# A change to a kernel

A Trainium2 kernel in Tile for eight cores. Each change is traced through the code before it is run; then its result is given, and at the end why.

## The inputs

From the reference program:

~~~python
kernel_name = 'mk_adj_preln_d4_adj_r2_2ba728'
~~~

The reference program's inputs, by name, type and shape, before any split over the cores:

~~~text
x: bfloat16 [4096, 128]
adj: bfloat16 [4096, 4096]
L0_gnn_W_in: bfloat16 [128, 128]
L0_gnn_W_out: bfloat16 [128, 128]
L1_gnn_W: bfloat16 [128, 128]
L1_gnn_b: bfloat16 [128]
L2_gnn_W: bfloat16 [128, 128]
L2_gnn_b: bfloat16 [128]
L3_gnn_W: bfloat16 [128, 128]
L3_gnn_b: bfloat16 [128]
~~~

## The kernel

This version passes the check below.

~~~python
from concourse import bass, mybir
from concourse.masks import make_identity
BF = mybir.dt.bfloat16
F32 = mybir.dt.float32
ACT = mybir.ActivationFunctionType
ALU = mybir.AluOpType
EPS = 1e-5
NC_ = 8
T = 4
def input_shard_spec():
    rows = ("core_a", "core_b", "hbm")
    return {"adj": (rows, None), "x": (rows, None)}
def kernel(tc, ins, outs):
    nc = tc.nc
    out = outs[0]
    groups = [list(range(NC_))]
    with (
        tc.sbuf_pool(name="sb", bufs=1) as sb,
        tc.sbuf_pool(name="wk", bufs=4) as wk,
        tc.psum_pool(name="ps", bufs=2) as ps,
        tc.psum_pool(name="pz", bufs=1) as pz,
        tc.tile_pool(name="dr", bufs=1, space=bass.MemoryType.DRAM) as dr,
        tc.manual_schedule(
            engines={
                mybir.EngineType.PE, mybir.EngineType.SP, mybir.EngineType.Pool,
                mybir.EngineType.DVE, mybir.EngineType.Activation,
            }
        ),
    ):
        tab = sb.tile([128, 1], F32, name="tab")
        nc.vector.memset(tab[:], 0.0)
        tab2 = sb.tile([128, 1], BF, name="tab2")
        nc.scalar.activation(tab[:], tab[:], ACT.Silu)
        x_bf = sb.tile([128, T, 128], BF, name="x_bf")
        nc.sync.dma_start(
            out=x_bf[:].rearrange("p (h s) f -> p h s f", h=2),
            in_=ins["x"][:, :].rearrange("(h p s) f -> p h s f", h=2, s=2),
        )
        w0 = sb.tile([128, 256], BF, name="w0")
        nc.scalar.dma_start(out=w0[:, 0:128], in_=ins["L0_gnn_W_in"][:, :])
        nc.scalar.dma_start(out=w0[:, 128:256], in_=ins["L0_gnn_W_out"][:, :])
        a = []
        for h in range(2):
            for cg in range(2):
                tiles = []
                for t in range(T):
                    t_ = sb.tile([128, 4, 256], BF, name=f"a{h}{cg}_{t}")
                    nc.sync.dma_start(
                        out=t_[:],
                        in_=ins["adj"][:, :].rearrange(
                            "(i p s) (c h j) -> i s h p c j", i=2, s=2, c=NC_, h=2
                        )[t // 2, t % 2, h, :, 4 * cg : 4 * cg + 4, :],
                    )
                    tiles.append(t_)
                a.append(tiles)
        warm = sb.tile([128, 512], BF, name="warm")
        nc.vector.memset(warm[:], 0.0)
        wps = pz.tile([128, 512], F32, name="wps", tag="z3")
        for k in range(6):
            nc.tensor.matmul(wps[:], warm[:, 0:128], warm[:], start=True, stop=True)
        idf = sb.tile([128, 128], F32, name="idf")
        make_identity(nc, idf[:])
        idb = sb.tile([128, 128], BF, name="idb")
        nc.vector.tensor_copy(idb[:], idf[:])
        e0 = sb.tile([128, 128], BF, name="e0")
        nc.vector.memset(e0[:], 0.0)
        nc.vector.memset(e0[0:1, :], 1.0)
        epsc = sb.tile([128, 1], F32, name="epsc")
        nc.vector.memset(epsc[:], EPS)
        mhalf = sb.tile([128, T], F32, name="mhalf")
        nc.vector.memset(mhalf[:], -0.5)
        xh = [sb.tile([128, 2, 128], F32, name=f"x{h}") for h in range(2)]
        xt = [xh[t // 2][:, t % 2, :] for t in range(T)]
        degp1_all = sb.tile([128, T], F32, name="degp1")
        degp1 = [degp1_all[:, t : t + 1] for t in range(T)]
        at_01 = [[sb.tile([128, 4, 128, 2], BF, name=f"at{g}_{t}") for t in range(2)] for g in range(4)]
        at_23 = [sb.tile([128, 4, 2, 128, 2], BF, name=f"at{g}_23") for g in range(4)]
        def at_pairs(g, t):
            return at_01[g][t][:] if t < 2 else at_23[g][:, :, t - 2]
        def at(c, jq, iq):
            return at_pairs(2 * (jq // 2) + c // 4, iq)[:, c % 4, :, jq % 2]
        SETS = [[(0, 3), (1, 0), (1, 1), (1, 2), (1, 3)], [(2, 0), (2, 2), (2, 3)]]
        BLK = SETS[0] + SETS[1]
        blk = [sb.tile([128, 4, len(u), 4, 32], F32, name=f"blk{k}") for k, u in enumerate(SETS)]
        stg = [sb.tile([128, 4, len(u), 4, 32], F32, name=f"stg{k}") for k, u in enumerate(SETS)]
        def place(g, t):
            return [(k, u.index((g, t))) for k, u in enumerate(SETS) if (g, t) in u][0]
        def pairs(g, t):
            return a[g][t][:].rearrange("p c j -> p (c j)").bitcast(F32)
        def block_transposes(g, t):
            k, n = place(g, t)
            nc.vector.transpose(blk[k][:, :, n], pairs(g, t).rearrange("p (c a s) -> p a c s", c=4, a=4))
        def block_move(engine, k, b, a_):
            o, i = (
                t_[k][32 * p : 32 * p + 32, q].rearrange("p u c r -> p (u c r)") for t_, p, q in ((stg, a_, b), (blk, b, a_))
            )
            if engine is nc.vector:
                o, i = o.bitcast(BF), i.bitcast(BF)
            engine.tensor_copy(out=o, in_=i)
        def block_order(g, t, copy):
            k, n = place(g, t)
            copy(at_pairs(g, t).rearrange("p c (b r) v -> p b c (r v)", b=4), stg[k][:, :, n].bitcast(BF))
        def at_piece(c, jq, h, q0, n):
            g = 2 * (jq // 2) + c // 4
            if h == 1:
                return [(slice(0, 2), at_23[g][:, c % 4, :, q0 : q0 + n, jq % 2])]
            return [(t, at_01[g][t][:, c % 4, q0 : q0 + n, jq % 2]) for t in range(2)]
        def rstd(var, n, name, dp1=None):
            ve = wk.tile([128, n], F32, name=name + "v")
            if dp1 is None:
                nc.vector.tensor_scalar(ve[:], var, EPS, None, ALU.add)
            else:
                nc.vector.scalar_tensor_tensor(ve[:], var, EPS, dp1, ALU.add, ALU.mult)
            rs = wk.tile([128, n], F32, name=name)
            nc.gpsimd.tensor_tensor(rs[:], ve[:], mhalf[:, 0:n], ALU.pow)
            return rs
        def layernorm(src, dst, dp1=None):
            st = wk.tile([128, 6], F32, name="st")
            nc.vector.bn_stats(st[:], src)
            mv = wk.tile([128, 2], F32, name="mv")
            nc.vector.bn_aggr(mv[:], st[:])
            rs = rstd(mv[:, 1:2], 1, "rs", dp1)
            tmp = wk.tile([128, 128], F32, name="lt")
            nc.vector.tensor_scalar(tmp[:], src, mv[:, 0:1], 0.0, ALU.subtract, ALU.max)
            nc.gpsimd.tensor_scalar(dst[:], tmp[:], rs[:], 1.0, ALU.mult, ALU.mult)
        def transposes(g, t, copy=True):
            a32 = pairs(g, t).rearrange("p (c q) -> p c q", c=4)
            tr = ps.tile([128, 4, 128], F32, name="tr", tag="tr")
            for c in range(4):
                nc.tensor.transpose(tr[:, c, :], a32[:, c, :], idf[:])
            late = lambda: nc.vector.tensor_copy(at_pairs(g, t).rearrange("p c i v -> p c (i v)").bitcast(F32), tr[:])
            return late() if copy else late
        gi = sb.tile([128, T, 130], BF, name="gi")
        go = [sb.tile([128, 2, 130], BF, name=f"go{k}") for k in range(2)]
        for t_ in [gi] + go:
            nc.vector.memset(t_[:, :, 128:130], 1.0)
        st0 = sb.tile([128, T, 6], F32, name="st0")
        mv0 = sb.tile([128, T, 2], F32, name="mv0")
        for k in range(T):
            nc.vector.bn_stats(st0[:, k, :], x_bf[:, k, :])
        for k in range(T):
            nc.vector.bn_aggr(mv0[:, k, :], st0[:, k, :])
        rs0 = rstd(mv0[:, :, 1], T, "rs0")
        h0 = sb.tile([128, T, 128], BF, name="h0")
        for k in range(T):
            nc.vector.tensor_scalar(h0[:, k, :], x_bf[:, k, :], mv0[:, k, 0:1], 0.0, ALU.subtract, ALU.max)
        transposes(0, 0)
        h0t_ps = [
            pz.tile([128, 2, 128], BF, name="h0t_ps0", tag="z0"), ps.tile([128, 2, 128], BF, name="h0t_ps1", tag="tr")
        ]
        h0t = [sb.tile([128, 2, 128], BF, name=f"h0t{k}") for k in range(2)]
        for k in range(2):
            for t in range(2):
                nc.tensor.transpose(h0t_ps[k][:, t, :], h0[:, 2 * k + t, :], idb[:])
            (nc.scalar.copy, nc.vector.tensor_copy)[k](h0t[k][:], h0t_ps[k][:])
        def times_w0(k, g_ps, lo):
            for t in range(2):
                nc.tensor.matmul(g_ps[:, t, :], h0t[k][:, t, :], w0[:, lo : lo + 128], start=True, stop=True)
        go_ps = [pz.tile([128, 2, 128], F32, name=f"go_ps{k}", tag=f"z{1 + k}") for k in range(2)]
        gi_ps = pz.tile([128, T, 128], F32, name="gi_ps", tag="z3")
        late = transposes(0, 1, copy=False)
        for k in range(2):
            times_w0(k, go_ps[k], 128)
        for t in range(2):
            nc.scalar.activation(go[0][:, t, 0:128], go_ps[0][:, t, :], ACT.Copy, scale=rs0[:, t : t + 1])
        nc.vector.tensor_tensor(
            go[1][:, :, 0:128], go_ps[1][:], rs0[:, 2:4].unsqueeze(2).broadcast_to([128, 2, 128]), ALU.mult
        )
        late()
        transposes(0, 2)
        for k in range(2):
            times_w0(k, gi_ps[:, 2 * k : 2 * k + 2, :], 0)
        for t in range(T):
            nc.gpsimd.tensor_copy(xt[t], x_bf[:, t, :])
        gall = sb.tile([128, NC_, T, 130], BF, name="gall")
        pmsg = [sb.tile([128, NC_, 2, 130], BF, name=f"pmsg{h}") for h in range(2)]
        pall = [sb.tile([128, NC_, 2, 130], BF, name=f"pall{h}") for h in range(2)]
        hall = [[sb.tile([128, NC_, 128], BF, name=f"h{l}_{t}") for t in range(T)] for l in range(4)]
        hown = [[sb.tile([128, 128], BF, name=f"o{l}_{t}") for t in range(T)] for l in range(4)]
        PIECES = ((0, 0, 64), (0, 64, 64), (1, 0, 64), (1, 64, 32), (1, 96, 32))
        fin = [
            t_[:].rearrange("p c t f -> p (c t f)")[:, 0 : NC_ * 256].rearrange("p (c s f) -> p c s f", c=NC_, s=2)
            for t_ in pall + [gall]
        ] + [sb.tile([128, NC_, 2, 128], BF, name=f"fin{k}")[:] for k in range(3, len(PIECES))]
        fpc = [sb.tile([128, 2, 128], BF, name=f"fpc{k}") for k in range(len(PIECES))]
        nc.gpsimd.memset(pmsg[1][:, :, :, 129:130], 0.0)
        shared = [gall[:], pall[0][:], pall[1][:]] + fin[3:] + [t_[:] for l in hall for t_ in l]
        with tc.collective(replica_groups=groups, shared_outs=shared, sems=24) as cc:
            sems = list(cc.sems)
            def gather(dst, src):
                s = sems.pop()
                inc = cc.remote_dma_broadcast_einops(dst, src, remote_sem=s, repeat="R p f -> S p R f")
                cc.wait_inc(s, inc, acquire=[dst])
            def exchange(dst, src):
                s = sems.pop()
                d, r = (t_[:].rearrange("p c a b -> p c (a b)") for t_ in (dst, src))
                inc = cc.remote_dma_broadcast_einops(d, r, remote_sem=s, rearrange="R P S F -> S P R F")
                cc.wait_inc(s, inc, acquire=[dst[:]])
            def partials(g, ks, tags, between=lambda t: None):
                h = g // 2
                pp = [(ps if tag[0] in "tp" else pz).tile([128, 2, 129], F32, name=f"p{tag}", tag=tag) for tag in tags]
                def mm(k, p, t, s):
                    a4 = a[g][t][:, k].rearrange("p (q s) -> p q s", s=2)
                    nc.tensor.matmul(
                        p[:, s, :], a4[:, :, s], go[t // 2][:, t % 2, 0:129], start=(t == 0), stop=(t == T - 1)
                    )
                for t in range(T):
                    between(t)
                    for k, p in zip(ks, pp):
                        mm(k, p, t, 0)
                for k, p in zip(ks, pp):
                    for t in range(T):
                        mm(k, p, t, 1)
                    nc.scalar.copy(pmsg[h][:, 4 * (g % 2) + k, :, 0:129], p[:])
            acc = []
            pending = []
            def tick():
                for p in list(pending):
                    p[0] -= 1
                    if p[0] <= 0:
                        pending.remove(p)
                        p[1]()
            def flush():
                while pending:
                    pending.sort(key=lambda p: p[0])
                    pending.pop(0)[1]()
            def start_steps(steps):
                for after, emit in steps:
                    if after == 0:
                        emit()
                    else:
                        pending.append([after, emit])
            def norm_steps(t0, iq, l, dis=True):
                st = wk.tile([128, 6], F32, name="st")
                mv = wk.tile([128, 2], F32, name="mv")
                ve = wk.tile([128, 1], F32, name="ve")
                rs = wk.tile([128, 1], F32, name="rs")
                tmp = wk.tile([128, 128], F32, name="lt")
                dst = hown[l][iq]
                def var_rstd():
                    if dis:
                        nc.vector.scalar_tensor_tensor(ve[:], mv[:, 1:2], EPS, degp1[iq], ALU.add, ALU.mult)
                    else:
                        nc.vector.tensor_scalar(ve[:], mv[:, 1:2], EPS, None, ALU.add)
                    nc.gpsimd.tensor_tensor(rs[:], ve[:], mhalf[:, 0:1], ALU.pow)
                def last():
                    nc.gpsimd.tensor_scalar(dst[:], tmp[:], rs[:], 1.0, ALU.mult, ALU.mult)
                    gather(hall[l][iq][:], dst[:])
                return [
                    (t0, lambda: nc.vector.bn_stats(st[:], xt[iq])),
                    (t0 + 5, lambda: nc.vector.bn_aggr(mv[:], st[:])),
                    (t0 + 8, var_rstd),
                    (t0 + 9, lambda: nc.vector.tensor_scalar(
                        tmp[:], xt[iq], mv[:, 0:1], 0.0, ALU.subtract, ALU.max)),
                    (t0 + 13, last),
                ]
            def a_gi(t, groups, first, last):
                n = 0
                for g in groups:
                    for c in range(4 * (g % 2), 4 * (g % 2) + 4):
                        for v in range(2):
                            jq = 2 * (g // 2) + v
                            nc.tensor.matmul(
                                acc[t][:], at(c, jq, t), gall[:, c, jq, 0:129],
                                start=(first and n == 0), stop=(last and n == 8 * len(groups) - 1),
                            )
                            n += 1
                            tick()
            def deg_step(dm, dg):
                return lambda: nc.vector.scalar_tensor_tensor(dm[:], dg[:], 0.0, dg[:], ALU.is_le, ALU.max)
            def col_sum(h):
                sps = ps.tile([128, 2, 130], F32, name="sps", tag="tr")
                for r in range(NC_):
                    nc.tensor.matmul(
                        sps[:].rearrange("p t f -> p (t f)"), idb[:], pall[h][:, r, :, :].rearrange("p t f -> p (t f)"),
                        start=(r == 0), stop=(r == NC_ - 1),
                    )
                    tick()
                    tick()
                return sps
            def col_ops(h, sps):
                dg = wk.tile([128, 2], F32, name="cdg")
                dm = wk.tile([128, 2], F32, name="cdm")
                def update(t):
                    k = t % 2
                    nc.vector.scalar_tensor_tensor(
                        xt[t], sps[:, k, 0:128], dm[:, k : k + 1], xt[t], ALU.mult, ALU.add
                    )
                return {
                    f"D{h}": lambda: nc.vector.tensor_reduce(
                        dg[:], pall[h][:, :, :, 128].rearrange("p c t -> p t c"), mybir.AxisListType.X, ALU.add),
                    f"M{h}": deg_step(dm, dg),
                    f"R{h}": lambda: nc.vector.reciprocal(dm[:], dm[:]),
                    f"u{2 * h}": lambda: update(2 * h),
                    f"u{2 * h + 1}": lambda: update(2 * h + 1),
                }
            def row_ops(t):
                dg = wk.tile([128, 1], F32, name="rdg")
                dm = wk.tile([128, 1], F32, name="rdm")
                norm = [step for _, step in norm_steps(0, t, 0, False)]
                return {
                    f"d{t}": lambda: nc.vector.tensor_copy(dg[:], acc[t][:, 128:129]),
                    f"m{t}": deg_step(dm, dg),
                    f"r{t}": lambda: nc.vector.reciprocal(dm[:], dm[:]),
                    f"x{t}": lambda: nc.vector.scalar_tensor_tensor(
                        xt[t], acc[t][:, 0:128], dm[:], xt[t], ALU.mult, ALU.add),
                    **{f"{c}{t}": step for c, step in zip("bavtg", norm)},
                    f"p{t}": lambda: nc.vector.tensor_scalar(degp1[t], dg[:], 1.0, None, ALU.add),
                }
            for t in range(T):
                nc.scalar.activation(gi[:, t, 0:128], gi_ps[:, t, :], ACT.Copy, scale=rs0[:, t : t + 1])
            for k in range(4):
                partials(0, [k], [("pp", "tr")[k % 2]])
            for u in SETS[0]:
                block_transposes(*u)
            nc.gpsimd.tensor_copy(tab2[:], a[2][0][:, 0, 0:1])
            gather(gall[:].rearrange("p c t f -> p c (t f)"), gi[:].rearrange("p t f -> p (t f)"))
            nc.gpsimd.memset(pmsg[0][:, :, :, 129:130], 0.0)
            partials(1, range(4), ["z0", "z1", "z2", "z3"])
            exchange(pall[0], pmsg[0])
            on_pool = [(0, b, b) for b in range(4)] + [(1, b, b) for b in range(4)]
            turns = [(b, a_) for b in range(4) for a_ in range(4) if a_ != b]
            on_pool[4:4] = [(0, *u) for u in turns[:6]]
            on_pool += [(1, *u) for u in turns[:2]]
            on_dve = [(0, *u) for u in turns[6:]] + [(1, *u) for u in turns[2:]]
            for u in on_pool[:10]:
                block_move(nc.gpsimd, *u)
            late = transposes(2, 1, copy=False)
            block_transposes(2, 0)
            late()
            block_transposes(2, 2)
            block_transposes(2, 3)
            for u in on_pool[10:]:
                block_move(nc.gpsimd, *u)
            for _ in range(2):
                block_move(nc.vector, *on_dve.pop(0))
            partials(2, range(4), ["z0", "z1", "z2", "z3"])
            def between(t):
                transposes(3, t)
                block_move(nc.vector, *on_dve.pop())
            partials(3, range(4), ["z0", "z1", "z2", "z3"], between)
            exchange(pall[1], pmsg[1])
            for u in on_dve:
                block_move(nc.vector, *u)
            acc += [pz.tile([128, 129], F32, name=f"acc{t}", tag=f"z{t}") for t in range(T)]
            def early(t):
                a_gi(t, [g for g in range(4) if (g, t) not in BLK], True, False)
            def rest(t):
                a_gi(t, [g for g in range(4) if (g, t) in BLK], False, True)
            for t in range(3):
                early(t)
            for g, t in sorted(BLK, key=lambda u: u[1]):
                block_order(g, t, nc.scalar.copy if (g, t) in ((1, 1), (1, 2), (1, 3), (0, 3)) else nc.vector.tensor_copy)
            w = []
            for l in (1, 2, 3):
                t_ = sb.tile([128, 128], BF, name=f"w{l}")
                nc.scalar.dma_start(out=t_[:], in_=ins[f"L{l}_gnn_W"][:, :])
                w.append(t_)
            brow = sb.tile([128, 3, 128], BF, name="brow")
            nc.gpsimd.memset(brow[:], 0.0)
            for k, l in enumerate((1, 2, 3)):
                nc.scalar.dma_start(out=brow[0:1, k, :], in_=ins[f"L{l}_gnn_b"][:].unsqueeze(0))
            bb = sb.tile([128, 128], BF, name="bb")
            nc.scalar.dma_start(out=bb[:], in_=ins["L1_gnn_b"][:].unsqueeze(0).broadcast_to([128, 128]))
            ops = col_ops(0, col_sum(0))
            rest(0)
            early(3)
            ops |= col_ops(1, col_sum(1))
            rest(1)
            rest(2)
            rest(3)
            for t in range(T):
                ops |= row_ops(t)
            order = "D0 D1 M0 M1 R0 R1 u0 u1 d0 m0 r0 x0 b0 a0 v0 t0 g0 u2 u3 d1 m1 r1 x1 b1 a1 v1 t1 g1 d2 m2 p0 r2 p1 x2 b2 d3 a2 m3 v2 r3 t2 g2 x3 b3 p2 a3 p3 v3 t3 g3"
            for name in order.split():
                ops[name]()
            def layer(l, blocks, own, finish):
                z, left = {}, {}
                for jq, iqs in blocks:
                    if callable(jq):
                        jq()
                        continue
                    for iq in iqs:
                        if iq not in z:
                            bank = iq % T
                            shape = [128, 128] if iq < T else [128, 2, PIECES[iq - T][2]]
                            z[iq] = pz.tile(shape, F32, name=f"z{l}{iq}", tag=f"z{bank}")
                            left[iq] = T
                        left[iq] -= 1
                    for c in range(NC_):
                        for iq in iqs:
                            first = left[iq] == T - 1 and c == 0
                            for n, (part, rhs) in enumerate(
                                [(slice(None), at(c, jq, iq))] if iq < T else at_piece(c, jq, *PIECES[iq - T])
                            ):
                                nc.tensor.matmul(
                                    z[iq][:, part], hall[l][jq][:, c, :], rhs, start=first and n == 0,
                                    stop=(left[iq] == 0 and c == NC_ - 1 and not own),
                                )
                            if iq < T or PIECES[iq - T][2] == 64 or c % 2:
                                tick()
                    for iq in iqs:
                        if left[iq] == 0:
                            if own and iq < T:
                                nc.tensor.matmul(z[iq][:], hown[l][iq][:], idb[:], start=False, stop=True)
                            elif own:
                                h, q0, n = PIECES[iq - T]
                                for k in range(2):
                                    nc.tensor.matmul(
                                        z[iq][:, k, :], hown[l][2 * h + k][:], idb[:, q0 : q0 + n],
                                        start=False, stop=(k == 1),
                                    )
                            start_steps(finish(iq, z[iq]))
            def tiles(iq, *names):
                return [wk.tile([128, 128], F32, name=n) for n in names]
            def norm_sqrt_steps(t0, iq, l, late):
                st = wk.tile([128, 6], F32, name="st")
                mv = wk.tile([128, 2], F32, name="mv")
                sq = wk.tile([128, 1], F32, name="sq")
                rs = wk.tile([128, 1], F32, name="rs")
                tmp = wk.tile([128, 128], F32, name="lt")
                dst = hown[l][iq]
                def root():
                    nc.scalar.activation(sq[:], mv[:, 1:2], ACT.Sqrt, bias=epsc[:], scale=1.0)
                    nc.vector.tensor_scalar(tmp[:], xt[iq], mv[:, 0:1], 0.0, ALU.subtract, ALU.max)
                def last():
                    nc.vector.tensor_scalar(dst[:], tmp[:], rs[:], dis[:, iq : iq + 1], ALU.mult, ALU.mult)
                    gather(hall[l][iq][:], dst[:])
                return [
                    (t0, lambda: nc.vector.bn_stats(st[:], xt[iq])),
                    (t0 + 4, lambda: nc.vector.bn_aggr(mv[:], st[:])),
                    (t0 + 6, root),
                    (t0 + 10 + late, lambda: nc.vector.reciprocal(rs[:], sq[:])),
                    (t0 + 12 + late, last),
                ]
            def w_steps(z, k, iq, bias=False, t0=8):
                zt = wk.tile([128, 128], BF, name="zt")
                zw = ps.tile([128, 128], F32, name="zw", tag=("tr", "pp")[iq % 2])
                def copy():
                    if k == 0:
                        nc.scalar.copy(zt[:], z[:])
                    else:
                        nc.vector.tensor_tensor(zt[:], z[:], dis_row[:, :, iq], ALU.mult)
                def add():
                    nc.tensor.matmul(zw[:], e0[:], brow[:, k, :], start=True, stop=False)
                def mm():
                    nc.tensor.matmul(zw[:], zt[:], w[k][:], start=not bias, stop=True)
                return zw, [(0, copy)] + [(2, add)] * bias + [(t0 - bias, mm)]
            def fin_1a(iq, z):
                zw, steps = w_steps(z, 0, iq)
                (zb,) = tiles(iq, "zb")
                def act():
                    nc.scalar.activation(hown[1][iq][:], zb[:], ACT.Silu)
                    gather(hall[1][iq][:], hown[1][iq][:])
                return steps + [
                    (9, lambda: nc.vector.tensor_tensor(zb[:], zw[:], bb[:], ALU.add)),
                    (13, act),
                ]
            def fin_1b(iq, z):
                zw, steps = w_steps(z, 0, iq, bias=True)
                (sl,) = tiles(iq, "sl")
                def act():
                    nc.scalar.activation(sl[:], zw[:], ACT.Silu)
                    if iq == T - 1:
                        nc.scalar.activation(tab[:], epsc[:], ACT.Sqrt)
                return steps + [
                    (9, act),
                    (13, lambda: nc.vector.tensor_tensor(xt[iq], xt[iq], sl[:], ALU.add)),
                ] + norm_steps(18, iq, 2)
            def fin_2(iq, z):
                t0, late = ((8, 0), (9, 4), (11, 1), (13, 0))[iq]
                zw, steps = w_steps(z, 1, iq, True, t0)
                return steps + [
                    (t0, lambda: nc.vector.scalar_tensor_tensor(xt[iq], zw[:], 0.0, xt[iq], ALU.max, ALU.add)),
                ] + norm_sqrt_steps(t0 + 4, iq, 3, late)
            out_v = out[:, :].rearrange("(c h q s) f -> h q c s f", c=NC_, h=2, s=2)
            def fin_3(iq, z):
                k = iq - T
                h, q0, n = PIECES[k]
                rows = slice(q0, q0 + n)
                zt = ztp[k]
                zw = ps.tile([128, 2, 128], F32, name="zwp", tag=("tr", "pp")[k % 2])
                fpc = sb.tile([128, 2, 128], BF, name=f"fpc{k}")
                def copy():
                    nc.vector.tensor_tensor(
                        zt[:, :, rows], z[:], dis_row[:, rows, 2 * h : 2 * h + 2].rearrange("p q v -> p v q"), ALU.mult
                    )
                def add():
                    b = brow[:, 2:3, :].broadcast_to([128, 2, 128])
                    nc.tensor.matmul(zw[:], e0[:], b, start=True, stop=False)
                def mm():
                    for v in range(2):
                        nc.tensor.matmul(zw[:, v, :], zt[:, v, :], w[2][:], start=False, stop=(v == 1))
                def send():
                    nc.vector.scalar_tensor_tensor(fpc[rows], zw[rows], 0.0, xh[h][rows], ALU.max, ALU.add)
                    gather(fin[k][rows].rearrange("p c s f -> p c (s f)"), fpc[rows].rearrange("p s f -> p (s f)"))
                    nc.sync.dma_start(out=out_v[h][rows], in_=fin[k][rows])
                t0 = 9 if k == 1 else 8
                return [(0, copy), (2, add), (t0, mm), (t0, send)]
            ALL = (0, 1, 2, 3)
            layer(
                0,
                [(0, (0, 1)), (0, (2,)), (0, (3,)), (1, (0, 1)), (1, (2, 3)), (2, (0, 1)), (3, (0,)), (3, (1,)),
                 (2, (2,)), (3, (2,)), (2, (3,)), (3, (3,))],
                False, fin_1a,
            )
            dis = sb.tile([128, T], F32, name="dis")
            nc.gpsimd.tensor_tensor(dis[:], degp1_all[:], mhalf[:], ALU.pow)
            dis_d = dr.tile([128, T], F32, name="dis_d")
            dis_row = sb.tile([128, 128, T], F32, name="dis_row")
            nc.sync.dma_start(out=dis_d[:], in_=dis[:])
            nc.sync.dma_start(
                out=dis_row[:].rearrange("p q t -> p (q t)"),
                in_=dis_d[:].rearrange("q t -> (q t)").unsqueeze(0).broadcast_to([128, 128 * T]),
            )
            ztp = [sb.tile([128, 2, 128], BF, name=f"ztp{k}") for k in range(len(PIECES))]
            def clear():
                for t_ in ztp:
                    nc.gpsimd.memset(t_[:], 0.0)
            layer(
                1,
                [(0, (0, 1)), (1, (0, 1)), (2, (0, 1)), (3, (0,)), (3, (1,))]
                + [(jq, (iq,)) for iq in (2, 3) for jq in ALL],
                False, fin_1b,
            )
            layer(
                2,
                [(0, (0, 1)), (1, (0, 1)), (0, (2, 3)), (2, (0, 1)), (clear, ()), (3, (0,)), (3, (1,)), (1, (2,)), (2, (2,)), (3, (2,)),
                 (1, (3,)), (2, (3,)), (3, (3,))],
                True, fin_2,
            )
            layer(
                3,
                [(0, (4, 5)), (1, (4, 5)), (0, (7,)), (2, (4, 5)), (1, (7,)), (0, (6,)), (3, (4,)), (3, (5,)), (1, (6,)), (2, (6,)),
                 (3, (6,)), (2, (7,)), (3, (7,))] + [(jq, (8,)) for jq in ALL],
                True, fin_3,
            )
            flush()
~~~

## The check

Each version is built for the chip and then run in the instruction-level simulator with its race detector on. The run must end, and the outputs must be finite and agree with the reference within bounds. A version can fail by a data race, a semaphore race, a deadlock, NaN or inf, wrong values, a read of memory that it has not written, or a refusal by the build. The simulator fills memory that was never written with NaN and refuses most reads of bytes that still belong to an earlier tile. Tile gives a tile its slot at its first write; tiles of one tag take their slots in the order in which the code first writes them, while other ready work may be reordered; a deadlock over slots is found when the kernel is built.

## Change 1, to the kernel above

~~~diff
--- before.py
+++ after.py
@@ -371,7 +371,7 @@
             rest(3)
             for t in range(T):
                 ops |= row_ops(t)
-            order = "D0 D1 M0 M1 R0 R1 u0 u1 d0 m0 r0 x0 b0 a0 v0 t0 g0 u2 u3 d1 m1 r1 x1 b1 a1 v1 t1 g1 d2 m2 p0 r2 p1 x2 b2 d3 a2 m3 v2 r3 t2 g2 x3 b3 p2 a3 p3 v3 t3 g3"
+            order = "D0 D1 M0 M1 R0 R1 u0 u1 d0 m0 r0 x0 b0 a0 v0 t0 g0 u2 d1 m1 u3 r1 x1 b1 d2 a1 m2 v1 r2 t1 g1 x2 p0 b2 p1 a2 d3 v2 m3 t2 g2 r3 p2 x3 b3 p3 a3 v3 t3 g3"
             for name in order.split():
                 ops[name]()
             def layer(l, blocks, own, finish):
@@ -468,7 +468,7 @@
                     (13, lambda: nc.vector.tensor_tensor(xt[iq], xt[iq], sl[:], ALU.add)),
                 ] + norm_steps(18, iq, 2)
             def fin_2(iq, z):
-                t0, late = ((8, 0), (9, 4), (11, 1), (13, 0))[iq]
+                t0, late = ((8, 0), (9, 4), (13, 1), (13, 0))[iq]
                 zw, steps = w_steps(z, 1, iq, True, t0)
                 return steps + [
                     (t0, lambda: nc.vector.scalar_tensor_tensor(xt[iq], zw[:], 0.0, xt[iq], ALU.max, ALU.add)),
@@ -495,7 +495,7 @@
                     nc.vector.scalar_tensor_tensor(fpc[rows], zw[rows], 0.0, xh[h][rows], ALU.max, ALU.add)
                     gather(fin[k][rows].rearrange("p c s f -> p c (s f)"), fpc[rows].rearrange("p s f -> p (s f)"))
                     nc.sync.dma_start(out=out_v[h][rows], in_=fin[k][rows])
-                t0 = 9 if k == 1 else 8
+                t0 = (8, 11, 9, 11, 8)[k]
                 return [(0, copy), (2, add), (t0, mm), (t0, send)]
             ALL = (0, 1, 2, 3)
             layer(
@@ -525,7 +525,7 @@
             )
             layer(
                 2,
-                [(0, (0, 1)), (1, (0, 1)), (0, (2, 3)), (2, (0, 1)), (clear, ()), (3, (0,)), (3, (1,)), (1, (2,)), (2, (2,)), (3, (2,)),
+                [(0, (0, 1)), (1, (0, 1)), (0, (2, 3)), (2, (0, 1)), (clear, ()), (1, (2,)), (3, (0,)), (3, (1,)), (2, (2,)), (3, (2,)),
                  (1, (3,)), (2, (3,)), (3, (3,))],
                 True, fin_2,
             )
~~~

### Trace

1. The diff, hunk by hunk.
- `order`: re-sequences the DVE/Pool closures around the degree, update and norm work of tiles 1 to 3. It touches `acc` (z1 to z3), `sps` (tag tr), `xt`, wk tiles and the gathers g1 to g3.
- `fin_2`: for iq=2 t0 goes from 11 to 13, late stays 1. It touches `zw` (tag tr), `xt[2]` and the gather of `hall[3][2]`.
- `fin_3`: t0 becomes (8, 11, 9, 11, 8)[k]. It touches `zw` (tr/pp), `fpc` and `fin` gathers.
- layer 2: `(1, (2,))` moves ahead of `(3, (0,))`. It touches z2 and `hall[2][1]`.

2. Is any name lost, doubled or placed before its producer? The first 17 names are unchanged through g0. The rest: u2 d1 m1 u3 r1 x1 b1 d2 a1 m2 v1 r2 t1 g1 x2 p0 b2 p1 a2 d3 v2 m3 t2 g2 r3 p2 x3 b3 p3 a3 v3 t3 g3. Each of tiles 1, 2, 3 has d, m, r, x, b, a, v, t, g in that order, and p0 to p3 each follow their d. u2 precedes x2 and u3 precedes x3, so `xt[2]` and `xt[3]` take both additions before `bn_stats`. The values are unchanged.

3. Can the earlier `d1`, `d2` or `d3` make DVE wait on PE work that waits on DVE? PE's `col_sum(1)`, `rest(1)`, `rest(2)`, `rest(3)` are all emitted before `for name in order.split()`, and they read `at` from earlier `block_order` copies, `gall` and `pall`. None needs an op in `order`. Layer 0's z1 needs `x1` to free `acc[1]`, and that is already emitted before `layer(0, ...)`. No cycle.

4. Do wk slots hold under the new interleaving? rdg, rdm, st, mv, ve, rs and lt each get four tiles here with `bufs=4`; first writes run tile 0, 1, 2, 3 in every tag (b0 b1 b2 b3; t0 t1 t2 t3). No tile in this set needs a slot from a later op of the set. The gathers remain g0, g1, g2, g3, so `sems.pop()` gives the same assignment. The total is 1 + 2 + 16 + 5 = 24, matching `sems=24`.

5. Layer 2, counted in ticks from its start. (0,(0,1)) to 16, (1,(0,1)) to 32, (0,(2,3)) to 48, (2,(0,1)) to 64, (1,(2,)) to 72, (3,(0,)) to 80, (3,(1,)) to 88, (2,(2,)) to 96, (3,(2,)) to 104, three blocks of iq 3 to 128. z2 still gets jq 0, 1, 2, 3 once each, so `left[2]` reaches 0 at 104; its start is only in jq 0. Layer 1's last gather, iq 3, is emitted at 18+13 = 31 ticks into layer 2, while `hall[2][3]` is first read at 72. No read precedes its writer.

6. Is `hall[3]` gathered in code before layer 3 reads it? The last step is at t0+4+12+late after the finish.
- iq 0: 80+24 = 104.
- iq 1: 88+29 = 117.
- iq 2: 104+30 = 134.
- iq 3: 128+29 = 157.
Layer 3 reads jq 0 from 128, jq 1 from 144, jq 2 from 164 (after (0,(7,)), four ticks because a 32-row piece ticks on odd c) and jq 3 from 192. The tightest is jq 0: 104 against 128. All close, and the gather order is intact.

7. Inside `fin_2` for iq 2: copy 104, add 106, mm 116, update 117, stats 121, aggr 125, root 127, reciprocal 132, last 134. Each consumer follows its producer. Roots of iq 0 to 3 fall at 98, 107, 127, 151 and reciprocals at 102, 115, 132, 155; the four-deep lt and rs tags recycle only layer 1 tiles, whose last readers end by tick 31.

8. Does a delayed reader in `fin_3` block a `zw` slot? Finishes: k0 200, k1 208, k2 232, k3 240, k4 256. Adds fall at 202, 210, 234, 242, then in the flush; sends at 208, 219, 241, 251, then the flush. Tag tr (two slots) holds k0, k2, k4: k4 needs k0, read at 208. k2 needs the layer 2 iq 2 or iq 0 slot, read by 117. Tag pp holds k1, k3; layer 2's iq 1 and iq 3 were read at 97 and 141. z0 for k4 opens at 240, after k0's copy at 200. Nothing waits on a later instruction.

9. With equal t0, is `send` emitted before `mm`? `return [(0, copy), (2, add), (t0, mm), (t0, send)]` appends mm first; `tick` walks the list in order, and `flush` uses a stable sort. mm precedes send.

10. Could remote writes into the aliases `pall` and `gall` come early? Those buffers are last read by `D1`, `col_sum(1)` and `rest(3)`; g3 still follows u3, d3 and x3, and every core needs all cores' `hall[0][3]` before reaching `fin`. The chain survives.

11. No fault is found. The riskiest altered access is layer 3's read of `hall[3][2]`, whose gather moved to 134; `(2, (4, 5))` begins at 164, which closes it. The forecast is a pass, with residual doubt over unseen builder behaviour.

Verdict before the run: it passes the check (chance of passing: 92 in 100).

### Result

The version passed the check.

## Why change 1 passed

A near version read memory that it had not written, or went out of bounds:

~~~text
concourse.bass_interp.WorkerFailure: Worker process crashed during simulation: 1 (exit code 1), 2 (exit code 1), 3 (exit code 1), 4 (exit code 1), 5 (exit code 1), 6 (exit code 1), 7 (exit code 1), 8 (exit code 1)
Worker 1 raised RuntimeError: Attempt to read data for psum tensor zwp_1711 (id: 70) accessed memory that's potentially conflicting with
- zwp_1574 (line 482, id: 65)
(The other workers' errors are in this exception's `raised`, and on stderr.)
~~~

From that version to this one:

~~~diff
--- before.py
+++ after.py
@@ -496,5 +496,5 @@
                     gather(fin[k][rows].rearrange("p c s f -> p c (s f)"), fpc[rows].rearrange("p s f -> p (s f)"))
                     nc.sync.dma_start(out=out_v[h][rows], in_=fin[k][rows])
-                t0 = (8, 11, 9, 11, 0)[k]
+                t0 = (8, 11, 9, 11, 8)[k]
                 return [(0, copy), (2, add), (t0, mm), (t0, send)]
             ALL = (0, 1, 2, 3)
~~~

The place most easily broken is the PSUM order inside `fin_3`. The first write of `zw` must be `add`, whose matmul has `start=True`; `mm` uses `start=False`. `return [(0, copy), (2, add), (t0, mm), (t0, send)]` keeps that order only while t0 is at least 2, since at 2 `add` still comes first in the list. In (8, 11, 9, 11, 8) every value is. For k=4, `flush` sorts by remaining count: 2, then 8, with `mm` before `send` because the sort is stable.

The near version had 0 for k=4. `start_steps` emits a step with `after == 0` at once, so `copy`, `mm` and `send` ran ahead of `add`. `mm` then accumulated into a slot of tag tr that no `start=True` matmul of this tile had opened. Tag tr has two slots, so the older tile `zwp_1574` is likely the piece k=0. The refused read is likely the accumulation of `mm`; the message names the two tensors but not the instruction.

The deciding rule comes from the Trainium skill's PSUM page: a matmul without `first_mm` accumulates where the written bit is set. The message adds that this read of another tile's bytes was refused; the simulator refuses most such reads. On a chip the near version would likely add stale sums (not run).

The other reorderings keep each producer ahead of its reader.

The trace in hindsight. Steps 2, 6, 8 and 9 carried the forecast. Step 8 records the adds at 202, 210, 234 and 242, and then in the flush, against sends at 208, 219, 241 and 251, which is the margin the near version lost for k=4. Step 9 asks about `mm` against `send` and leaves the `add`-before-`mm` condition implicit, and step 11 names `hall[3][2]` as the riskiest access instead. Recounted finishes 200, 208, 232, 240 and 256, the layer 2 gathers 104, 117, 134 and 157, and the 24 semaphores all agree with the code. The pass settles the doubt over builder behaviour for this version in the simulator.

To carry over. When delays of deferred steps that share a PSUM tile are changed, check for every index that the `start=True` matmul is still emitted before the accumulating matmul and the read, including delays of 0 that run at once and the final flush.
